# A change to a kernel

A Trainium2 kernel in raw Bass. Each change is traced through the code before it is run; then its result is given, and at the end why.

## The inputs

From the reference program:

~~~python
kernel_name = 'mk_conv_seq_d4_conv_nchw256_r2_39f99b'
~~~

The reference program's inputs, by name, type and shape:

~~~text
x: float32 [32, 128, 32, 32]
L0_conv_weight: float32 [4, 4, 32]
L0_conv_bias: float32 [4, 32]
L1_conv_ln_w: float32 [128]
L1_conv_ln_b: float32 [128]
L1_conv_W_in: float32 [512, 128]
L1_conv_conv_w: float32 [256, 4]
L1_conv_conv_b: float32 [256]
L1_conv_W_x: float32 [40, 256]
L1_conv_W_dt: float32 [256, 8]
L1_conv_b_dt: float32 [256]
L1_conv_A_log: float32 [256, 16]
L1_conv_Dp: float32 [256]
L1_conv_W_out: float32 [128, 256]
L2_conv_Wq: float32 [128, 128]
L2_conv_bq: float32 [128]
L2_conv_Wk: float32 [128, 128]
L2_conv_bk: float32 [128]
L2_conv_Wv: float32 [128, 128]
L2_conv_bv: float32 [128]
L2_conv_gamma: float32 [1]
L3_conv_theta_w: float32 [64, 128]
L3_conv_phi_w: float32 [64, 128]
L3_conv_conv_w: float32 [128, 128]
L3_conv_gamma: float32 [128]
L3_conv_beta: float32 [128]
~~~

## The kernel

This version passes the check below. Parts that the changes do not touch are left out, as marked.

~~~python
from contextlib import ExitStack
import concourse.bass as bass
from concourse import mybir
NB, C, HH, WW = 32, 128, 32, 32
L = HH * WW
F = C // 4
DI = 2 * C
NH = DI // C
NS = 16
KC = 4
DR = C // 16
CH = 512
NCH = L // CH
BCR = 2 * NS
NROW = 3 * BCR
TB = L // 128
HD = C // 2
STEPS = NCH * NS
TILES = TB
GT = 2
NG = 2 * TILES // GT
GL = GT * 128
EPS0, EPS_LN, EPS_BN = 1e-5, 1e-5, 1e-5
def build(nc, x, w0, b0, ln_w, ln_b, w_in, conv_w, conv_b, w_x, w_dt, b_dt, a_log, dp, w_out,
          w_q, b_q, w_k, b_k, w_v, b_v, gam, th_w, ph_w, cv_w, bn_g, bn_b, out):
    fp32, bf16 = mybir.dt.float32, mybir.dt.bfloat16
    ALU = mybir.AluOpType
    ACT = mybir.ActivationFunctionType
    AX = mybir.AxisListType.X
    ctx = ExitStack()
    with ctx:
        def sb(name, shape, dt=fp32):
            return ctx.enter_context(nc.sbuf_tensor(name, shape, dt))
        def pb(name, shape):
            return ctx.enter_context(nc.psum_tensor(name, shape, fp32))
        def sem(name):
            return ctx.enter_context(nc.semaphore(name))
        x2_dram = nc.dram_tensor("x2_scratch", [NB, C, L], fp32).ap()
        f_dram = nc.dram_tensor("f_scratch", [NB, C, L], fp32).ap()
        ident = sb("ident", [128, 128])
        mask32 = sb("mask32", [128, 32])
        sel = sb("sel", [128, BCR, 128], bf16)
        cent = sb("cent", [128, 128])
        avg = sb("avg", [128, 128])
        m0 = sb("m0", [128, 128])
# ... lines 46 to 88 left out
        bc = sb("bc", [128, L], bf16)
        mid = sb("mid", [128, CH], bf16)
        da = sb("da", [128, 2, NH, CH])
        dbu = sb("dbu", [128, 2, NH, CH])
        hs = sb("hs", [128, 2, NH, CH])
        hlast = sb("hlast", [128, NS, NH])
        cs = sb("cs", [128, 2, CH])
        pa = sb("pa", [128, 2, NH, CH])
        pc = sb("pc", [128, NH, CH])
        x1 = sb("x1", [128, L])
        x1g = sb("x1g", [128, L])
        qa = sb("qa", [128, L])
        ka = sb("ka", [128, L])
# ... lines 102 to 114 left out
        SLOTS = len(fbuf)
        ROUNDS = NB // (2 * SLOTS)
        psE = pb("psE", [128, 2, CH])
        psY = pb("psY", [128, NH, CH])
        psR = pb("psR", [128, CH])
        psT = pb("psT", [128, 2, CH])
        psA = pb("psA", [128, CH])
        def flat(t):
            return t[:, :, :].rearrange("p a n -> p (a n)")
        def split(t):
            return flat(t).rearrange("p (j n) -> p j n", j=TB)
        S = {}
        def s(name):
            if name not in S:
                S[name] = sem(name)
            return S[name]
        for name in ("weights_in", "consts_made", "setup_chain", "mean0", "stats_chain", "stats_act",
                     "st_centred", "st_turned", "st_copied", "st_gram",
                     "x_in", "xr_in0", "xr_in1", "x2_out", "f_out", "fin_chain", "fin_act", "pe_setup",
                     "fscaled", "fsum"):
            s(name)
        for k in range(4):
            s(f"xl{k}")
        for k in range(SLOTS):
            s(f"fl{k}")
            s(f"out{k}")
        PER = dict(
            cent_mm=NCH, xcen_ok=NCH, sq_ok=NCH, var_mm=NCH, lnv_ok=NCH, rs_ok=NCH, xn_ok=NCH,
            xi_mm=2 * NCH, xi_ok=2 * NCH, tap0=2 * NCH, conv=2 * (KC - 1) * NCH, z_mm=2 * NCH, z_ok=2 * NCH, xc_ok=2 * NCH,
            dbl_mm=NCH, dt_ok=NCH, hi_ok=NCH, r1_ok=NCH, midb_ok=NCH, mid_ok=NCH, r2_ok=NCH, low_ok=NCH,
            dpre_mm=2 * NCH, sp_abs=2 * NCH, sp_relu=2 * NCH, sp_exp=2 * NCH, sp_ln=2 * NCH,
            delta_ok=2 * NCH, du_ok=2 * NCH,
            b_mm=STEPS, c_mm=STEPS, dbu_ok=STEPS, c_ok=STEPS, da_ok=2 * STEPS, h_ok=2 * STEPS,
            hlast_ok=NS, prod=STEPS, pair=STEPS // 2, pair_mm=STEPS // 2, g_ok=NCH,
            x1_mm=NCH, x1_ok=NCH, x1g_ok=NCH,
            q_mm=1, k_mm=2, v_mm=2, q_ok=1, k_ok=2, v_ok=2,
            e_mm=16, nm_ok=16, p_ok=16, turn=32, pt_ok=32, rinv_ok=16, pn_ok=16, av_mm=NG,
            out_ok=NG, bn_ok=NG // 2,
        )
        for name in PER:
            s(name)
        def wait(eng, name, b, k):
            value = b * PER[name] + k
            if isinstance(value, int) and value <= 0:
                return
            eng.wait_ge(S[name], value)
        def at(eng, name, value):
            if isinstance(value, int) and value <= 0:
                return
            eng.wait_ge(S[name], value)
        PARAMS = [
# ... lines 166 to 176 left out
        TILE_AT = [6, 7, 11, 12, 13, 14, 15, 16]
        TILE_STEP = {16 * m + TILE_AT[t]: (m, t) for m in range(2) for t in range(TILES)}
        LATE = 4
        AT_C, AT_X, AT_Z, AT_P = 2, 5, 9, 11
        AT_R, AT_Q, AT_V = 3, 4, 6
        def cols(c):
            return slice(c * CH, (c + 1) * CH)
        mark = {}
        with nc.Block() as block:
            @block.gpsimd
            def _(pool):
                n = [0]
                def link(ins):
                    n[0] += 1
                    ins.then_inc(S["consts_made"], 1)
                    pool.wait_ge(S["consts_made"], n[0])
                link(pool.memset(ident[:, :], 0.0))
                link(pool.affine_select(out=ident[:, :], in_=ident[:, :], compare_op=ALU.not_equal, fill=1.0,
# ... lines 195 to 204 left out
                def front(fb, fc, r):
                    h = {AT_P + 3: 0, AT_P + 4: 1}.get(r)
                    if h is not None:
                        i = 2 * fc + h + 1
                        wait(pool, "sp_relu", fb, i)
                        wait(pool, "sp_ln", fb, i)
                        pool.tensor_tensor(delta[:, h, cols(fc)], delta[:, h, cols(fc)], sp_l[:, h, :], ALU.add
                                           ).then_inc(S["delta_ok"], 1)
                        wait(pool, "delta_ok", fb, i)
                        wait(pool, "xc_ok", fb, i)
                        wait(pool, "x1_mm", fb - 1, fc + 1)
                        pool.tensor_tensor(du[:, h, cols(fc)], delta[:, h, cols(fc)], xc[:, h, cols(fc)], ALU.mult
                                           ).then_inc(S["du_ok"], 1)
                def products(b, k):
                    pair, sl = k // 2, k % 2
                    wait(pool, "h_ok", b, 2 * k + 2)
                    wait(pool, "c_ok", b, k + 1)
                    c_all = cs[:, sl, :].unsqueeze(1).to_broadcast([128, NH, CH])
                    if k % 2 == 0:
                        wait(pool, "pair_mm", b, pair - 1)
                        pool.tensor_tensor(pa[:, pair % 2, :, :], hs[:, sl, :, :], c_all, ALU.mult
                                           ).then_inc(S["prod"], 1)
                    else:
                        wait(pool, "pair", b, pair)
                        pool.tensor_tensor(pc[:, :, :], hs[:, sl, :, :], c_all, ALU.mult
                                           ).then_inc(S["prod"], 1)
                    if k < NS:
                        pool.tensor_copy(hlast[:, k, :], hs[:, sl, :, CH - 1]).then_inc(S["hlast_ok"], 1)
                    if k % 2 == 1:
                        wait(pool, "prod", b, k + 1)
                        pool.tensor_tensor(pa[:, pair % 2, :, :], pa[:, pair % 2, :, :], pc[:, :, :], ALU.add
                                           ).then_inc(S["pair"], 1)
                def image(b, scan, more):
                    for c in range(NCH):
                        for r in range(NS):
                            if c == 0 and scan:
                                front(b, 1, r)
                            if c == 1 and more:
                                front(b + 1, 0, r)
                            if scan:
                                products(b, NS * c + r)
# ... lines 246 to 253 left out
            def _(dve):
# ... lines 255 to 259 left out
                def link(ins, name="stats_chain"):
                    n[0] += 1
                    ins.then_inc(S[name], 1)
                    dve.wait_ge(S[name], n[0])
# ... lines 264 to 272 left out
                def stat(m):
                    for q in range(2):
                        at(dve, "st_turned", 2 * m + q + 1)
                        at(dve, "st_gram", 2 * m + q - 1)
                        dve.tensor_copy(turned[q], psT[:, q, :]).then_inc(S["st_copied"], 1)
# ... lines 278 to 292 left out
                def cov(i, j):
                    return q0[:, 5 * i + j:5 * i + j + 1]
                def mean(i):
                    return q0[:, 5 * i + 4:5 * i + 5]
                def low(i, j):
                    return q0[:, 20 + 4 * i + j:21 + 4 * i + j]
                def inv(i, j):
                    return q0[:, 36 + 4 * i + j:37 + 4 * i + j]
                def mix(k, i):
                    return q0[:, 52 + 4 * k + i:53 + 4 * k + i]
# ... lines 303 to 350 left out
                def front(fb, fc, r):
# ... lines 352 to 358 left out
                    if r == AT_Z + 2:
                        wait(dve, "r1_ok", fb, fc + 1)
                        dve.tensor_copy(mid[2 * BCR:NROW, :], rem[2 * BCR:NROW, 0, :]).then_inc(S["mid_ok"], 1)
                    if r == AT_Z + 3:
                        wait(dve, "mid_ok", fb, fc + 1)
                        dve.tensor_tensor(rem[2 * BCR:NROW, 1, :], rem[2 * BCR:NROW, 0, :], mid[2 * BCR:NROW, :],
                                          ALU.subtract).then_inc(S["r2_ok"], 1)
                    if r == AT_Z + 4:
                        wait(dve, "r2_ok", fb, fc + 1)
                        dve.tensor_copy(bc[2 * BCR:NROW, cols(fc)], rem[2 * BCR:NROW, 1, :]).then_inc(S["low_ok"], 1)
                def normed(fb, fc):
                    wait(dve, "rs_ok", fb, fc + 1)
                    wait(dve, "xcen_ok", fb, fc + 1)
                    dve.tensor_tensor(xn[:, :], xcen[:, :], rstd[:, :], ALU.mult).then_inc(S["xn_ok"], 1)
                def rows(fb, fc):
                    wait(dve, "dbl_mm", fb, fc + 1)
                    dve.tensor_copy(dts[NROW:NROW + DR, :], psE[NROW:NROW + DR, 0, :]).then_inc(S["dt_ok"], 1)
                    wait(dve, "hi_ok", fb, fc + 1)
                    dve.tensor_tensor(rem[0:NROW, 0, :], psE[0:NROW, 0, :], bc[0:NROW, cols(fc)], ALU.subtract
                                      ).then_inc(S["r1_ok"], 1)
                def inputs(b, k):
                    ch, sl = k // NS, k % 2
                    wait(dve, "b_mm", b, k + 1)
                    if k % NS == 0:
                        wait(dve, "du_ok", b, NH * (ch + 1))
                    wait(dve, "h_ok", b, 2 * (k - 1))
                    dve.tensor_tensor(dbu[:, sl, :, :], psR[:, :].unsqueeze(1).to_broadcast([128, NH, CH]),
                                      du[:, :, cols(ch)], ALU.mult).then_inc(S["dbu_ok"], 1)
                def scans(b, k):
                    ch, n_ = divmod(k, NS)
                    sl = k % 2
                    wait(dve, "prod", b, k - 1)
                    wait(dve, "hlast_ok", b, min(k - 1, NS))
                    if ch:
                        wait(dve, "hlast_ok", b, n_ + 1)
                    wait(dve, "dbu_ok", b, k + 1)
                    for h in range(NH):
                        wait(dve, "da_ok", b, 2 * k + h + 1)
                        dve.tensor_tensor_scan(hs[:, sl, h, :], da[:, sl, h, :], dbu[:, sl, h, :],
                                               hlast[:, n_, h:h + 1] if ch else 0.0, ALU.mult, ALU.add
                                               ).then_inc(S["h_ok"], 1)
                def gate(b, ch):
                    wait(dve, "pair_mm", b, NS // 2 * (ch + 1))
                    dve.tensor_tensor(g[:, :, cols(ch)], psY[:, :, :], sz[:, :, cols(ch)], ALU.mult
                                      ).then_inc(S["g_ok"], 1)
                def normalise(a, o):
                    if o - 1 in TILE_STEP:
                        m, t = TILE_STEP[o - 1]
                        i = TILES * m + t
                        sl = i % 2
                        wait(dve, "p_ok", a, i + 1)
                        dve.reciprocal(rinv[:, sl:sl + 1], rsum[:, sl:sl + 1]).then_inc(S["rinv_ok"], 1)
                        wait(dve, "rinv_ok", a, i + 1)
                        dve.tensor_scalar(p[:, sl, :], p[:, sl, :], rinv[:, sl:sl + 1], None, ALU.mult
                                          ).then_inc(S["pn_ok"], 1)
                def query(a):
                    wait(dve, "q_mm", a, 1)
                    dve.tensor_scalar(qa[:, :], flat(psE), c_bq, None, ALU.add).then_inc(S["q_ok"], 1)
                def row_max(a, o):
                    if o in TILE_STEP:
                        m, t = TILE_STEP[o]
                        i = TILES * m + t
                        wait(dve, "e_mm", a, i + 1)
                        wait(dve, "p_ok", a, i - 1)
                        dve.tensor_reduce(nm[:, i % 2:i % 2 + 1], flat(psE), AX, ALU.max, negate=True
                                          ).then_inc(S["nm_ok"], 1)
# ... lines 425 to 444 left out
                def image(b, scan, more, att, late):
                    for c in range(NCH):
                        for r in range(NS):
                            k = NS * c + r
                            now = [(b - 1, k)] if att else []
                            if late and k < LATE:
                                now.append((b - 2, 2 * NS + k))
                            if scan:
                                inputs(b, k)
                            front_of = (b, 1) if c == 0 and scan else (b + 1, 0) if c == 1 and more else None
                            if front_of and r == AT_C + 3:
                                normed(*front_of)
                            if front_of and r == AT_Z + 2:
                                rows(*front_of)
                            for a, o in now:
                                normalise(a, o)
                            if att and k == 2:
                                gate(b - 1, 1)
                            if scan and k == NS + 2:
                                gate(b, 0)
                            if front_of and r == AT_Z:
                                front(*front_of, r)
                            if scan:
                                scans(b, k)
                            if att and k == AT_Q + 1:
                                query(b - 1)
                            if front_of and r != AT_Z:
                                front(*front_of, r)
                            for a, o in now:
                                row_max(a, o)
                                attended(a, o)
# ... lines 476 to 497 left out
                def fin(i):
                    for k in range(SLOTS):
                        at(dve, "fscaled", i * SLOTS + k + 1)
                        dve.tensor_tensor(fbuf[k], fbuf[k], xbuf[k], ALU.add).then_inc(S["fsum"], 1)
# ... lines 502 to 505 left out
            def _(act):
# ... lines 507 to 511 left out
                def centre(i, k):
                    n = i * 4 + k
                    at(act, f"xl{k}", (i + 1) * 16)
                    at(act, "st_turned", 2 * (n - 1))
                    act.activation(centred[k % 2][:, :], slots[k][:, :], ACT.Identity, bias=c_nshift,
                                   accum_out=sums[:, bass.ds(n, 1)]).then_inc(S["st_centred"], 1)
# ... lines 518 to 526 left out
                def front(fb, fc, r):
# ... lines 528 to 532 left out
                    if r == AT_C + 2:
                        wait(act, "var_mm", fb, fc + 1)
                        act.activation(lnv[:, :], psE[:, 0, :], ACT.Ln, bias=c_v).then_inc(S["lnv_ok"], 1)
                        wait(act, "lnv_ok", fb, fc + 1)
                        act.activation(rstd[:, :], lnv[:, :], ACT.Exp, scale=-0.5).then_inc(S["rs_ok"], 1)
# ... lines 538 to 549 left out
                    if r == AT_Z:
                        for h in range(NH):
                            wait(act, "conv", fb, (KC - 1) * (NH * fc + h + 1))
                            act.activation(xc[:, h, cols(fc)], xc[:, h, cols(fc)], ACT.Silu).then_inc(S["xc_ok"], 1)
                        for h in range(NH):
                            wait(act, "z_mm", fb, 2 * fc + h + 1)
                            act.activation(sz[:, h, cols(fc)], psT[:, h, :], ACT.Silu, bias=c_wb[:, NH + h:NH + h + 1]
                                           ).then_inc(S["z_ok"], 1)
                    if r == AT_Z + 1:
                        wait(act, "dbl_mm", fb, fc + 1)
                        act.activation(bc[0:NROW, cols(fc)], psE[0:NROW, 0, :], ACT.Copy).then_inc(S["hi_ok"], 1)
                        act.preload_act_table_set("natural_log_exp_and_others")
                    if r in (AT_P, AT_P + 1):
                        h = r - AT_P
                        wait(act, "dpre_mm", fb, 2 * fc + h + 1)
                        act.activation(sp_e[:, h, :], psT[:, h, :], ACT.Abs, bias=c_bdt[:, h:h + 1]
                                       ).then_inc(S["sp_abs"], 1)
                        act.activation(delta[:, h, cols(fc)], psT[:, h, :], ACT.Relu, bias=c_bdt[:, h:h + 1]
# ... lines 568 to 574 left out
                def middle(fb, fc):
                    wait(act, "r1_ok", fb, fc + 1)
                    act.activation(bc[BCR:2 * BCR, cols(fc)], rem[BCR:2 * BCR, 0, :], ACT.Copy).then_inc(S["midb_ok"], 1)
                def decay(b, k):
                    ch, n = divmod(k, NS)
                    for h in range(NH):
                        if n == 0:
                            wait(act, "delta_ok", b, NH * ch + h + 1)
                        wait(act, "h_ok", b, 2 * (k - 2) + h + 1)
                        act.activation(da[:, k % 2, h, :], delta[:, h, cols(ch)], ACT.Exp,
                                       scale=neg_a[:, h, n:n + 1]).then_inc(S["da_ok"], 1)
                def c_row(b, k):
                    wait(act, "c_mm", b, k + 1)
                    wait(act, "prod", b, k - 1)
                    act.activation(cs[:, k % 2, :], psR[:, :], ACT.Copy).then_inc(S["c_ok"], 1)
                def turned_out(a, o):
                    if o - 1 in TILE_STEP:
                        m, t = TILE_STEP[o - 1]
                        i = TILES * m + t
                        for q in range(2):
                            wait(act, "turn", a, 2 * i + q + 1)
                            if t % GT == 0:
                                wait(act, "av_mm", a, i // GT - 1)
                            act.activation(pt[:, i // GT % 2, 4 * q:4 * q + 4, 128 * (t % GT):128 * (t % GT) + 128],
                                           psT[:, q, :].rearrange("p (j i) -> p j i", j=4), ACT.Copy
                                           ).then_inc(S["pt_ok"], 1)
                def key(a, m):
                    wait(act, "k_mm", a, m + 1)
                    if m == 0:
                        act.activation(ka[:, :], flat(psT), ACT.Identity, bias=c_bk).then_inc(S["k_ok"], 1)
                    else:
                        act.activation(ka[:, :], flat(psT), ACT.Copy).then_inc(S["k_ok"], 1)
                def value(a, m):
                    wait(act, "v_mm", a, m + 1)
                    act.activation(va[:, :, :], split(psT), ACT.Copy).then_inc(S["v_ok"], 1)
                def residual(b, ch):
                    wait(act, "x1_mm", b, ch + 1)
                    act.activation(x1[:, cols(ch)], psE[:, 1, :], ACT.Identity, bias=c_c0).then_inc(S["x1_ok"], 1)
                    wait(act, "out_ok", b - 1, NG // 4 * (ch + 1))
                    act.activation(x1g[:, cols(ch)], psE[:, 1, :], ACT.Identity, bias=c_c0g).then_inc(S["x1g_ok"], 1)
                def numer(a, o):
                    if o in TILE_STEP:
                        m, t = TILE_STEP[o]
                        i = TILES * m + t
                        wait(act, "nm_ok", a, i + 1)
                        wait(act, "turn", a, 2 * (i - 1))
                        act.activation(p[:, i % 2, :], flat(psE), ACT.Exp, bias=nm[:, i % 2:i % 2 + 1],
                                       accum_out=rsum[:, i % 2:i % 2 + 1]).then_inc(S["p_ok"], 1)
                BEFORE_DECAY = (AT_C + 2, AT_Z + 1, AT_P + 1)
                def image(b, scan, more, att, late):
                    for c in range(NCH):
                        for r in range(NS):
                            k = NS * c + r
                            now = [(b - 1, k)] if att else []
                            if late and k < LATE:
                                now.append((b - 2, 2 * NS + k))
                            front_of = (b, 1) if c == 0 and scan else (b + 1, 0) if c == 1 and more else None
                            if att and r == AT_Q + 1:
                                key(b - 1, c)
                            if scan:
                                c_row(b, k)
                            if att and r == AT_V + 1:
                                value(b - 1, c)
                            for a, o in now:
                                if r == 1:
                                    turned_out(a, o)
                            if front_of and r in BEFORE_DECAY:
                                front(*front_of, r)
                            if scan and (k < STEPS - 1 or more):
                                decay(*((b, k + 1) if k < STEPS - 1 else (b + 1, 0)))
                            if att and k == AT_R:
                                residual(b - 1, 1)
                            if scan and k == NS + AT_R:
                                residual(b, 0)
                            if front_of and r not in BEFORE_DECAY and r != AT_P:
                                front(*front_of, r)
                            if front_of and r == AT_Z + 2:
                                middle(*front_of)
                            for a, o in now:
                                if r != 1:
                                    turned_out(a, o)
                            for a, o in now:
                                numer(a, o)
                            if front_of and r == AT_P:
                                front(*front_of, r)
# ... lines 660 to 674 left out
                def images(dram, i, k):
                    return dram[bass.ds(2 * (i * SLOTS + k), 2), :, :].rearrange("a c l -> c a l")
                def fin(i):
                    for k in range(SLOTS):
                        at(act, f"fl{k}", 32 * (i + 1))
                        act.activation(fbuf[k], fbuf[k], ACT.Identity, bias=c_t, scale=c_s).then_inc(S["fscaled"], 1)
                        if k:
                            store(i, k - 1)
                    store(i, SLOTS - 1)
                def store(i, k):
                    at(act, "fsum", i * SLOTS + k + 1)
                    act.dma_start(images(out, i, k), fbuf[k]).then_inc(S[f"out{k}"], 16)
# ... lines 687 to 690 left out
            def _(pe):
                def mm(dst, lhsT, rhs, start=True, stop=True):
                    return pe.matmul(dst, lhsT, rhs, start=start, stop=stop)
                def wide(dst, lhsT, rhs, rows=128):
                    for c in range(NCH):
                        last = mm(dst[0:rows, c, :], lhsT, rhs[:, c * CH:(c + 1) * CH])
                    return last
# ... lines 698 to 702 left out
                def st_turn(m, k, q):
                    at(pe, "st_centred", m + 1)
                    at(pe, "st_copied", 2 * (m - 1) + q + 1)
                    for j in range(4):
                        last = pe.transpose(psT[:, q, 128 * j:128 * j + 128],
                                            centred[k][:, (4 * q + j) * 128:(4 * q + j + 1) * 128], ident[:, :])
                    last.then_inc(S["st_turned"], 1)
                def st_gram(m, q, start=False, stop=False):
                    at(pe, "st_copied", 2 * m + q + 1)
                    for j in range(4):
                        blk = turned[q][:, 128 * j:128 * j + 128]
                        last = mm(psR[:, 0:128], blk, blk, start=start and j == 0, stop=stop and j == 3)
                    last.then_inc(S["st_gram"], 1)
                def stat(m, k, start=False):
                    for q in range(2):
                        st_turn(m + 1, 1 - k, q)
                        st_gram(m, q, start=start and q == 0)
# ... lines 720 to 736 left out
                pe.transpose(psY[:, 1, 0:128], m0[:, :], ident[:, :])
                mm(psY[:, 0, 0:1], m0[:, :], c_mean).then_inc(S["pe_setup"], 1)
                pe.wait_ge(S["stats_chain"], mark["m0_rows"])
                mm(psT[:, 0, 0:128], m0_rows[:, :], cent[:, :])
                mm(psT[:, 1, 0:1], cent[:, :], c_c0).then_inc(S["pe_setup"], 1)
                pe.wait_ge(S["stats_chain"], mark["m0_done"])
                def front(what, fb, fc, att):
                    if what == "centre":
                        at(pe, "x_in", 16 * (fb + 1))
                        wait(pe, "sp_relu", fb, 2 * fc)
                        if att:
                            wait(pe, "pt_ok", *att["turned7"])
                        mm(psT[:, 0, :], m0c[:, :], xin[:, cols(fc)]).then_inc(S["cent_mm"], 1)
                    if what == "gates":
                        if att:
# ... lines 752 to 754 left out
                        for h in range(NH):
                            mm(psT[:, h, :], w_in_t[:, DI + C * h:DI + C * h + C], xn[:, :]).then_inc(S["z_mm"], 1)
                    if what == "steps":
                        wait(pe, "dt_ok", fb, fc + 1)
                        wait(pe, "z_ok", fb, 2 * fc + 2)
                        for h in range(NH):
                            mm(psT[:, h, :], w_dt_t[NROW:NROW + DR, C * h:C * h + C], dts[NROW:NROW + DR, :]
                               ).then_inc(S["dpre_mm"], 1)
                    if what == "variance":
                        wait(pe, "sq_ok", fb, fc + 1)
                        if att:
                            wait(pe, "p_ok", *att["tile7"])
                        mm(psE[:, 0, :], avg[:, :], sq[:, :]).then_inc(S["var_mm"], 1)
                    if what == "inner":
                        wait(pe, "xn_ok", fb, fc + 1)
                        if att:
                            wait(pe, "k_ok", *att["k"])
                        for h in range(NH):
                            mm(psT[:, h, :], w_in_t[:, C * h:C * h + C], xn[:, :]).then_inc(S["xi_mm"], 1)
                    if what == "rows":
                        wait(pe, "xc_ok", fb, 2 * fc + 2)
                        if att:
                            wait(pe, "p_ok", *att["tile1"])
                        for h in range(NH):
                            last = mm(psE[0:NROW + DR, 0, :], w_x_t[:, h, :], xc[:, h, cols(fc)],
                                      start=(h == 0), stop=(h == NH - 1))
                        last.then_inc(S["dbl_mm"], 1)
                def b_row(b, k):
                    ch, n_ = divmod(k, NS)
                    if n_ == 0:
                        wait(pe, "low_ok", b, ch + 1)
                        wait(pe, "midb_ok", b, ch + 1)
                    wait(pe, "c_ok", b, k)
                    mm(psR[:, :], sel[0:NROW, n_, :], bc[0:NROW, cols(ch)]).then_inc(S["b_mm"], 1)
                def c_row(b, k):
                    ch, n_ = divmod(k, NS)
                    wait(pe, "dbu_ok", b, k + 1)
                    mm(psR[:, :], sel[0:NROW, NS + n_, :], bc[0:NROW, cols(ch)]).then_inc(S["c_mm"], 1)
                def sum_states(b, k):
                    pr, h = k // 2 - 1, k % 2
                    ch, q = divmod(pr, NS // 2)
                    if q == 0 and h == 0:
                        wait(pe, "g_ok", b, ch)
                    wait(pe, "pair", b, pr + 1)
                    last = mm(psY[:, h, :], ident[:, :], pa[:, pr % 2, h, :], start=(q == 0), stop=(q == NS // 2 - 1))
                    if h == 1:
                        last.then_inc(S["pair_mm"], 1)
                def skip_term(b, ch, h):
                    wait(pe, "xc_ok", b, NH * ch + h + 1)
                    mm(psY[:, h, :], dp_diag[:, h, :], xc[:, h, cols(ch)], start=False, stop=False)
                def residual(b, ch, front, late):
                    wait(pe, "g_ok", b, ch + 1)
                    at(pe, f"xr_in{ch}", 16 * (b + 1))
                    if late:
                        wait(pe, "p_ok", *late)
                    mm(psE[:, 1, :], m0[:, :], xres[:, cols(ch)], stop=False)
                    for h in range(NH):
                        last = mm(psE[:, 1, :], w_out_t[:, h, :], g[:, h, cols(ch)], start=False, stop=(h == NH - 1))
                    last.then_inc(S["x1_mm"], 1)
                def energy(a, m, t, front, scan):
# ... lines 815 to 818 left out
                        wait(pe, "k_ok", a, m + 1)
                        if m == 1 and front:
                            wait(pe, "lnv_ok", front[0], front[1] + 1)
                        if m == 1 and scan:
                            wait(pe, "x1g_ok", a + 1, 1)
                    if t == 2 and front:
                        for name in ("hi_ok", "dt_ok", "r1_ok"):
                            wait(pe, name, front[0], front[1] + 1)
                    wait(pe, "p_ok", a, i)
                    for c in range(NCH):
                        last = mm(psE[:, c, :], queries[:, 128 * t:128 * t + 128], ka[:, cols(c)])
                    last.then_inc(S["e_mm"], 1)
                def turn(a, m, t, front):
# ... lines 832 to 843 left out
                def values(a, m, t, half):
                    i = (TILES * m + t) // GT
                    if half == 0:
                        wait(pe, "out_ok", a, i)
                    wait(pe, "pt_ok", a, 2 * GT * (i + 1) - 1 + half)
                    for j in range(TB // 2 * half, TB // 2 * (half + 1)):
                        last = mm(psA[:, 0:GL], va[:, j, :], pt[:, i % 2, j, :], start=(j == 0), stop=(j == TB - 1))
                    if half:
                        last.then_inc(S["av_mm"], 1)
                def project(a, m, c, front, other):
# ... lines 854 to 864 left out
                    if m == 0:
                        if c == 0 and front:
                            wait(pe, "lnv_ok", front[0], front[1] + 1)
                        if c == 1:
                            wait(pe, "x1g_ok", a, NCH)
                        last = mm(psE[:, c, :], w_q_t[:, :], x1[:, cols(c)])
                        if c == NCH - 1:
                            last.then_inc(S["q_mm"], 1)
                def project_values(a, m, front):
                    if front:
                        wait(pe, "xi_ok", front[0], 2 * front[1] + 2)
                    wait(pe, "k_ok", a, m + 1)
                    src, w = ((x1, w_v_t), (x2, cv_t))[m]
                    for j in range(TB):
                        last = mm(split(psT)[:, j, :], src[:, 128 * j:128 * j + 128], w[:, :])
                    last.then_inc(S["v_mm"], 1)
                ORDER = [
# ... lines 882 to 898 left out
                FRONT = ("centre", "variance", "inner", "gates", "rows", "steps")
                def image(b, scan, more, att, late):
                    for c in range(NCH):
                        if c == 0:
                            front_of = (b, 1) if scan else None
                            old = (b - 2, 1) if late else None
                        else:
                            front_of = (b + 1, 0) if more else None
                            old = (b - 1, 0) if att else None
                        beside = {}
                        if old:
                            beside.update(turned7=(old[0], 16 * old[1] + 16), tile7=(old[0], 8 * old[1] + 8))
                        if att:
                            beside.update(k=(b - 1, c + 1), turned1=(b - 1, 16 * c + 4), tile1=(b - 1, 8 * c + 2))
                        for r in range(NS):
                            k = NS * c + r
                            now = [(b - 1, k)] if att else []
                            if late and k < LATE:
                                now.append((b - 2, 2 * NS + k))
                            need = beside if (old if r in (AT_C, AT_R) else att) else None
                            def work(names):
                                for what in names.split():
                                    if what in FRONT:
                                        if front_of:
                                            front(what, *front_of, need)
                                    elif what == "add":
                                        if scan and k >= 2:
                                            sum_states(b, k)
                                        elif att and k < 2:
                                            sum_states(b - 1, STEPS + k)
                                    elif what in ("skip0", "skip1"):
                                        if scan:
                                            skip_term(b, c, int(what == "skip1"))
                                    elif what == "residual":
                                        if att and c == 0:
                                            residual(b - 1, 1, front_of, (b - 2, 16) if late else None)
                                        if scan and c == 1:
                                            residual(b, 0, front_of, (b - 1, 8) if att else None)
                                    elif what in ("project0", "project1"):
                                        if att:
                                            project(b - 1, c, int(what == "project1"), front_of, late if c == 0 else scan)
                                    elif what == "project_values":
                                        if att:
                                            project_values(b - 1, c, front_of)
                                    for a, o in now:
                                        if what == "energy" and o in TILE_STEP:
                                            energy(a, *TILE_STEP[o], front_of, scan)
                                        if what == "turn" and o - 1 in TILE_STEP:
                                            turn(a, *TILE_STEP[o - 1], front_of)
                                        for half in range(2):
                                            last_tile = o - 2 - (half if what == "weigh" else 0)
                                            if (what == "weigh" or what == "weigh_rest" and half) and last_tile in TILE_STEP and TILE_STEP[last_tile][1] % GT == GT - 1:
                                                values(a, *TILE_STEP[last_tile], half)
                            before, between, after = ORDER[r]
                            work(before)
                            if scan:
                                c_row(b, k)
                            work(between)
                            if scan and (k < STEPS - 1 or more):
                                b_row(*((b, k + 1) if k < STEPS - 1 else (b + 1, 0)))
                            work(after)
                for what in FRONT:
                    front(what, 0, 0, None)
# ... lines 962 to 970 left out
            def _(sp):
                for dst, src in PARAMS:
                    sp.dma_start(dst, src).then_inc(S["weights_in"], 16)
                def load_stat(i, k):
                    at(sp, "st_centred", i * 4 + k - 3)
                    sp.dma_start(slots[k][:, :], x[bass.ds(i * 4 + k, 1), :, :].rearrange("a c l -> c (a l)")
                                 ).then_inc(S[f"xl{k}"], 16)
# ... lines 978 to 982 left out
                at(sp, "st_centred", NB)
                def load_x(b):
                    sp.dma_start(xin[:, :], x[bass.ds(b, 1), :, :].rearrange("a c l -> c (a l)")).then_inc(S["x_in"], 16)
                def load_residual(b, c):
                    sp.dma_start(xres[:, cols(c)], x[bass.ds(b, 1), :, cols(c)].rearrange("a c l -> c (a l)")
                                 ).then_inc(S[f"xr_in{c}"], 16)
                def image(b, scan, more, att, late):
                    if late:
                        wait(sp, "bn_ok", b - 2, NG // 2)
                        sp.dma_start(f_dram[bass.ds(b - 2, 1), :, :].rearrange("a c l -> c (a l)"), fa[:, :]
                                     ).then_inc(S["f_out"], 16)
                    if att and scan:
                        wait(sp, "x1_mm", b - 1, 2)
                        load_residual(b, 1)
                    if more:
                        wait(sp, "cent_mm", b, 2)
                        load_x(b + 1)
                    if scan:
                        wait(sp, "x1_mm", b, 1)
                        if more:
                            load_residual(b + 1, 0)
                    if att:
                        wait(sp, "out_ok", b - 1, NG // 2)
                        sp.dma_start(x2_dram[bass.ds(b - 1, 1), :, :].rearrange("a c l -> c (a l)"), x2[:, :]
                                     ).then_inc(S["x2_out"], 16)
                def images(dram, i, k):
                    return dram[bass.ds(2 * (i * SLOTS + k), 2), :, :].rearrange("a c l -> c a l")
                def load_fin(i):
                    for k in range(SLOTS):
                        at(sp, f"out{k}", 16 * i)
                        sp.dma_start(fbuf[k], images(f_dram, i, k)).then_inc(S[f"fl{k}"], 16)
                        sp.dma_start(xbuf[k], images(x2_dram, i, k)).then_inc(S[f"fl{k}"], 16)
                load_x(0)
                load_residual(0, 0)
                load_residual(0, 1)
                image(0, True, True, False, False)
                image(1, True, True, True, False)
                with sp.Fori(2, NB - 1) as b:
                    image(b, True, True, True, True)
                image(NB - 1, True, False, True, True)
                wait(sp, "x1_mm", NB, 0)
                at(sp, "f_out", 16 * 2 * SLOTS)
                at(sp, "x2_out", 16 * 2 * SLOTS)
# ... lines 1026 to 1034 left out
def kernel(x, L0_conv_weight, L0_conv_bias, L1_conv_ln_w, L1_conv_ln_b, L1_conv_W_in, L1_conv_conv_w, L1_conv_conv_b,
# ... lines 1036 to 1041 left out
    def col(v):
        return np.asarray(v).reshape(C, 1)
    def halves(v):
        v = np.asarray(v).reshape(NH, C, -1).transpose(1, 0, 2)
        return v
# ... lines 1047 to 1059 left out
    aps = {k: nc.dram_tensor(k, v.shape, mybir.dt.from_np(v.dtype), kind="ExternalInput").ap() for k, v in arrays.items()}
    out = nc.dram_tensor("out", (NB, C, L), mybir.dt.float32, kind="ExternalOutput").ap()
# ... lines 1062 to 1065 left out
~~~

## The check

Each version is built for the chip and then run in the instruction-level simulator with its race detector on. The run must end, and the outputs must be finite and agree with the reference within bounds. A version can fail by a data race, a semaphore race, a deadlock, NaN or inf, wrong values, a read of memory that it has not written, or a refusal by the build. The simulator fills memory that was never written with NaN and refuses most reads of bytes that still belong to an earlier tile.

## Change 1, to the kernel above

~~~diff
--- before.py
+++ after.py
@@ -20,6 +20,7 @@
 GT = 2
 NG = 2 * TILES // GT
 GL = GT * 128
+RING = 4
 EPS0, EPS_LN, EPS_BN = 1e-5, 1e-5, 1e-5
 def build(nc, x, w0, b0, ln_w, ln_b, w_in, conv_w, conv_b, w_x, w_dt, b_dt, a_log, dp, w_out,
           w_q, b_q, w_k, b_k, w_v, b_v, gam, th_w, ph_w, cv_w, bn_g, bn_b, out):
@@ -36,6 +37,7 @@
         def sem(name):
             return ctx.enter_context(nc.semaphore(name))
         x2_dram = nc.dram_tensor("x2_scratch", [NB, C, L], fp32).ap()
+        c_dram = nc.dram_tensor("c_scratch", [NCH, NS, CH], fp32).ap()
         f_dram = nc.dram_tensor("f_scratch", [NB, C, L], fp32).ap()
         ident = sb("ident", [128, 128])
         mask32 = sb("mask32", [128, 32])
@@ -92,7 +94,8 @@
         dbu = sb("dbu", [128, 2, NH, CH])
         hs = sb("hs", [128, 2, NH, CH])
         hlast = sb("hlast", [128, NS, NH])
-        cs = sb("cs", [128, 2, CH])
+        cs = sb("cs", [128, RING, 2, CH])
+        crow = sb("crow", [BCR, CH])
         pa = sb("pa", [128, 2, NH, CH])
         pc = sb("pc", [128, NH, CH])
         x1 = sb("x1", [128, L])
@@ -131,8 +134,10 @@
         for name in ("weights_in", "consts_made", "setup_chain", "mean0", "stats_chain", "stats_act",
                      "st_centred", "st_turned", "st_copied", "st_gram",
                      "x_in", "xr_in0", "xr_in1", "x2_out", "f_out", "fin_chain", "fin_act", "pe_setup",
-                     "fscaled", "fsum"):
+                     "fscaled", "fsum", "c_stored"):
             s(name)
+        for k in range(RING):
+            s(f"cl{k}")
         for k in range(4):
             s(f"xl{k}")
         for k in range(SLOTS):
@@ -141,10 +146,10 @@
         PER = dict(
             cent_mm=NCH, xcen_ok=NCH, sq_ok=NCH, var_mm=NCH, lnv_ok=NCH, rs_ok=NCH, xn_ok=NCH,
             xi_mm=2 * NCH, xi_ok=2 * NCH, tap0=2 * NCH, conv=2 * (KC - 1) * NCH, z_mm=2 * NCH, z_ok=2 * NCH, xc_ok=2 * NCH,
-            dbl_mm=NCH, dt_ok=NCH, hi_ok=NCH, r1_ok=NCH, midb_ok=NCH, mid_ok=NCH, r2_ok=NCH, low_ok=NCH,
+            dbl_mm=NCH, dt_ok=NCH, hi_ok=NCH, crow_ok=NCH, r1_ok=NCH, midb_ok=NCH, mid_ok=NCH, r2_ok=NCH, low_ok=NCH,
             dpre_mm=2 * NCH, sp_abs=2 * NCH, sp_relu=2 * NCH, sp_exp=2 * NCH, sp_ln=2 * NCH,
             delta_ok=2 * NCH, du_ok=2 * NCH,
-            b_mm=STEPS, c_mm=STEPS, dbu_ok=STEPS, c_ok=STEPS, da_ok=2 * STEPS, h_ok=2 * STEPS,
+            b_mm=STEPS, dbu_ok=STEPS, da_ok=2 * STEPS, h_ok=2 * STEPS,
             hlast_ok=NS, prod=STEPS, pair=STEPS // 2, pair_mm=STEPS // 2, g_ok=NCH,
             x1_mm=NCH, x1_ok=NCH, x1g_ok=NCH,
             q_mm=1, k_mm=2, v_mm=2, q_ok=1, k_ok=2, v_ok=2,
@@ -218,8 +223,8 @@
                 def products(b, k):
                     pair, sl = k // 2, k % 2
                     wait(pool, "h_ok", b, 2 * k + 2)
-                    wait(pool, "c_ok", b, k + 1)
-                    c_all = cs[:, sl, :].unsqueeze(1).to_broadcast([128, NH, CH])
+                    at(pool, f"cl{pair % RING}", (b * (STEPS // 2 // RING) + pair // RING + 1) * 16)
+                    c_all = cs[:, pair % RING, sl, :].unsqueeze(1).to_broadcast([128, NH, CH])
                     if k % 2 == 0:
                         wait(pool, "pair_mm", b, pair - 1)
                         pool.tensor_tensor(pa[:, pair % 2, :, :], hs[:, sl, :, :], c_all, ALU.mult
@@ -373,7 +378,7 @@
                 def rows(fb, fc):
                     wait(dve, "dbl_mm", fb, fc + 1)
                     dve.tensor_copy(dts[NROW:NROW + DR, :], psE[NROW:NROW + DR, 0, :]).then_inc(S["dt_ok"], 1)
-                    wait(dve, "hi_ok", fb, fc + 1)
+                    wait(dve, "crow_ok", fb, fc + 1)
                     dve.tensor_tensor(rem[0:NROW, 0, :], psE[0:NROW, 0, :], bc[0:NROW, cols(fc)], ALU.subtract
                                       ).then_inc(S["r1_ok"], 1)
                 def inputs(b, k):
@@ -558,6 +563,8 @@
                     if r == AT_Z + 1:
                         wait(act, "dbl_mm", fb, fc + 1)
                         act.activation(bc[0:NROW, cols(fc)], psE[0:NROW, 0, :], ACT.Copy).then_inc(S["hi_ok"], 1)
+                        at(act, "c_stored", (fb * NCH + fc) * 16)
+                        act.activation(crow[:, :], psE[0:BCR, 0, :], ACT.Copy).then_inc(S["crow_ok"], 1)
                         act.preload_act_table_set("natural_log_exp_and_others")
                     if r in (AT_P, AT_P + 1):
                         h = r - AT_P
@@ -583,10 +590,6 @@
                         wait(act, "h_ok", b, 2 * (k - 2) + h + 1)
                         act.activation(da[:, k % 2, h, :], delta[:, h, cols(ch)], ACT.Exp,
                                        scale=neg_a[:, h, n:n + 1]).then_inc(S["da_ok"], 1)
-                def c_row(b, k):
-                    wait(act, "c_mm", b, k + 1)
-                    wait(act, "prod", b, k - 1)
-                    act.activation(cs[:, k % 2, :], psR[:, :], ACT.Copy).then_inc(S["c_ok"], 1)
                 def turned_out(a, o):
                     if o - 1 in TILE_STEP:
                         m, t = TILE_STEP[o - 1]
@@ -631,8 +634,6 @@
                             front_of = (b, 1) if c == 0 and scan else (b + 1, 0) if c == 1 and more else None
                             if att and r == AT_Q + 1:
                                 key(b - 1, c)
-                            if scan:
-                                c_row(b, k)
                             if att and r == AT_V + 1:
                                 value(b - 1, c)
                             for a, o in now:
@@ -784,12 +785,8 @@
                     if n_ == 0:
                         wait(pe, "low_ok", b, ch + 1)
                         wait(pe, "midb_ok", b, ch + 1)
-                    wait(pe, "c_ok", b, k)
+                    wait(pe, "dbu_ok", b, k)
                     mm(psR[:, :], sel[0:NROW, n_, :], bc[0:NROW, cols(ch)]).then_inc(S["b_mm"], 1)
-                def c_row(b, k):
-                    ch, n_ = divmod(k, NS)
-                    wait(pe, "dbu_ok", b, k + 1)
-                    mm(psR[:, :], sel[0:NROW, NS + n_, :], bc[0:NROW, cols(ch)]).then_inc(S["c_mm"], 1)
                 def sum_states(b, k):
                     pr, h = k // 2 - 1, k % 2
                     ch, q = divmod(pr, NS // 2)
@@ -822,7 +819,7 @@
                         if m == 1 and scan:
                             wait(pe, "x1g_ok", a + 1, 1)
                     if t == 2 and front:
-                        for name in ("hi_ok", "dt_ok", "r1_ok"):
+                        for name in ("hi_ok", "crow_ok", "dt_ok", "r1_ok"):
                             wait(pe, name, front[0], front[1] + 1)
                     wait(pe, "p_ok", a, i)
                     for c in range(NCH):
@@ -951,8 +948,6 @@
                                                 values(a, *TILE_STEP[last_tile], half)
                             before, between, after = ORDER[r]
                             work(before)
-                            if scan:
-                                c_row(b, k)
                             work(between)
                             if scan and (k < STEPS - 1 or more):
                                 b_row(*((b, k + 1) if k < STEPS - 1 else (b + 1, 0)))
@@ -986,7 +981,27 @@
                 def load_residual(b, c):
                     sp.dma_start(xres[:, cols(c)], x[bass.ds(b, 1), :, cols(c)].rearrange("a c l -> c (a l)")
                                  ).then_inc(S[f"xr_in{c}"], 16)
+                def store_c(b, ch):
+                    wait(sp, "crow_ok", b, ch + 1)
+                    sp.dma_start(c_dram[ch, :, :], crow[NS:BCR, :]).then_inc(S["c_stored"], 16)
+                def load_c(b, pair):
+                    ch, q = divmod(pair, NS // 2)
+                    free = b * STEPS + 2 * (pair - RING) + 2
+                    if q == 0:
+                        at(sp, "c_stored", (b * NCH + ch + 1) * 16)
+                        free = (b * RING + 1) * (STEPS // RING) + 2 * (pair - RING) + 2 - STEPS // RING
+                    at(sp, "prod", free)
+                    sp.dma_start(cs[:, pair % RING, :, :].rearrange("p a n -> p (a n)"),
+                                 c_dram[ch:ch + 1, 2 * q:2 * q + 2, :].rearrange("c a n -> c (a n)").to_broadcast([128, 2 * CH])
+                                 ).then_inc(S[f"cl{pair % RING}"], 16)
                 def image(b, scan, more, att, late):
+                    def ahead(*pairs):
+                        for pair in pairs:
+                            if scan and pair < STEPS // 2:
+                                load_c(b, pair)
+                            elif scan and more:
+                                load_c(b + 1, pair - STEPS // 2)
+                    ahead(2, 3, 4)
                     if late:
                         wait(sp, "bn_ok", b - 2, NG // 2)
                         sp.dma_start(f_dram[bass.ds(b - 2, 1), :, :].rearrange("a c l -> c (a l)"), fa[:, :]
@@ -997,6 +1012,10 @@
                     if more:
                         wait(sp, "cent_mm", b, 2)
                         load_x(b + 1)
+                    ahead(5, 6)
+                    if scan:
+                        store_c(b, 1)
+                    ahead(7, 8, 9, 10, 11, 12)
                     if scan:
                         wait(sp, "x1_mm", b, 1)
                         if more:
@@ -1005,6 +1024,10 @@
                         wait(sp, "out_ok", b - 1, NG // 2)
                         sp.dma_start(x2_dram[bass.ds(b - 1, 1), :, :].rearrange("a c l -> c (a l)"), x2[:, :]
                                      ).then_inc(S["x2_out"], 16)
+                    ahead(13, 14)
+                    if more:
+                        store_c(b + 1, 0)
+                    ahead(15, 16, 17)
                 def images(dram, i, k):
                     return dram[bass.ds(2 * (i * SLOTS + k), 2), :, :].rearrange("a c l -> c a l")
                 def load_fin(i):
@@ -1015,6 +1038,9 @@
                 load_x(0)
                 load_residual(0, 0)
                 load_residual(0, 1)
+                store_c(0, 0)
+                load_c(0, 0)
+                load_c(0, 1)
                 image(0, True, True, False, False)
                 image(1, True, True, True, False)
                 with sp.Fori(2, NB - 1) as b:
~~~

### Trace

1. Hunks in order.
- `RING = 4` is new, as is DRAM `c_scratch` [2,16,512] fp32.
- `cs` becomes [128,4,2,512]; SBUF `crow` [32,512] is new.
- New semaphores are `c_stored`, `cl0..cl3` and `crow_ok` (per image 2). `c_mm` and `c_ok` go.
- Pool `products` waits on `cl{pair%4}` and reads `cs[:, pair % RING, sl, :]`.
- DVE `rows` waits on `crow_ok` in place of `hi_ok`.
- ACT `front` gains a copy of `psE[0:BCR, 0, :]` into `crow`; ACT `c_row` and its call go.
- PE `b_row` waits `dbu_ok` k instead of `c_ok` k; PE `c_row` and its call go. `energy` also waits on `crow_ok`.
- SP gains `store_c`, `load_c`, `ahead` and their calls.

2. Shapes and values. The old C row was `sel[0:NROW, NS + n_, :]` against `bc`, so C of state n is row 16+n of the 32-row group, assuming `sel` (its fill is left out) sums the three copies. The new path stores `crow[NS:BCR, :]`, partitions 16..31, into `c_dram[ch]`, [16,512] on both sides. `load_c` takes rows 2q and 2q+1 as [1,1024], broadcast to 128 partitions, into 1024 contiguous elements of a slot. Step k=2·pair+sl reads half `sl`, state 2q+sl. For k=21, pair 10 gives ch 1, q 2, sl 1, hence state 5 = 21-16. The values are plain fp32 copies. A repeated DMA source is legal, and the ACT copy reads PSUM and writes SBUF from partition 0. Every byte of `cs` that is read is written by a load first.

3. Ring counts. An image has 16 pairs, so each slot gets 4 loads. Pool waits (4b + pair//4 + 1)·16. Pair 0 of image 0 waits 16, pair 13 of image 5 waits (20+3+1)·16=384 on `cl1`, and pair 15 of image 31 waits 128·16=2048. Each equals the number of loads issued so far on that slot. Does the odd expression for q==0 give a different reuse point? STEPS is 32 and STEPS//RING is 8: (4b+1)·8 + 2(pair-4) + 2 - 8 = 32b + 2·pair - 6. The other branch gives 32b + 2(pair-4) + 2, the same number. For image 1 pair 0 it is 26, which is both products of image 0 pair 12, the previous user of slot 0. Pair 0 of image 0 gives -6, skipped. A slot is therefore refilled only after both of its readers, and those readers had waited on the slot's semaphore, so no two DMAs are in flight on one `cl`. That meets the rule on the Trainium skill's DMA page of one semaphore per in-flight slot.

4. `crow` and `c_dram`. ACT waits `c_stored` ≥ (2fb+fc)·16 before overwriting `crow`, so all earlier stores have landed. `store_c(b,ch)` waits `crow_ok` 2b+ch+1. Loads with q==0 wait (2b+ch+1)·16; later loads of that chunk follow on the same sequencer, after that wait. Can a store overwrite rows still being read? `store_c(b+1,0)` follows `load_c(b,14)`, which waited `prod` ≥ 32b+22. Pool reached that count only after waiting for pairs 0..7. `store_c(b,1)` follows `load_c(b,6)`, with `prod` ≥ 32b+6, past every chunk-1 load of image b-1. Both overwrites are ordered.

5. Is `bc` complete when DVE `rows` no longer waits `hi_ok`? The `hi_ok` copy and the `crow` copy are consecutive ACT instructions, and DVE waits only on the later. The PSUM page of the Trainium skill calls the ScalarE queue strict FIFO, and engine-attached updates fire on completion. The existing code leans on this too: `centre` on PE waits `sp_relu` alone before overwriting `psT[:, 0, :]`, though the earlier `sp_abs` instruction read it as well. The later wait covers the earlier write.

6. PSUM banks. The `crow` copy reads psE bank 0, partitions 0..31. DVE's `dts` copy, which waits only `dbl_mm`, reads partitions 96..103, a different quadrant, so it does not collide. The DVE subtract over 0..95 waits `crow_ok`. PE's next write to that bank in `energy` waits `crow_ok` and `r1_ok` (its first lines are left out). In image 0 the next write is `variance` for (1,0) at about k=18, after `dbu_ok` waits that follow DVE's r1 at k=11.

7. psR now has one writer and one reader. `b_row(b,k)` waits `dbu_ok` 32b+k, so DVE has finished row k-1; DVE waits `b_mm` k+1. For k=0 the wait covers the whole previous image.

8. Waits lost with `c_row`: ACT on `c_mm` and `prod`, Pool and PE on `c_ok`. `prod` guarded only the old `cs`. ACT's link to PE survives: `decay` waits `h_ok`, which follows `dbu_ok`, which follows `b_mm`. So at k=26 of image b, where ACT rewrites `bc` chunk 0, scans to step 24 are done and chunk 0's last `b_row` (k=15) has finished. For `bc` chunk 1 at k=10, scans to step 8 of image b are done. `sz` chunk 0 is rewritten at k=25, after `h_ok` of step 23, which follows the gate at k=18.
PE's link to ACT: does `residual(0,1)` in image 1, which has no `late`, still follow ACT's two reads of `psE[:, 1, :]` at k=19 of image 0? It waits `g_ok` from DVE at k=2, behind DVE's `da_ok` waits for image 1, and ACT issued those activations after k=19. It does.

9. Can SP's serial order block? In image b, pairs 0 and 1 are loaded beforehand; `ahead(2,3,4)` needs `prod` 32b-2, 32b and 32b+2. Then come `bn_ok` of b-2 (its late steps sit at k<4), `x1_mm` at about k=3 and `cent_mm` at about k=2. Pool already holds pairs up to 4, steps to 9, so these arrive. `attended` is left out; `LATE = 4` places its tail there.
`ahead(5,6)` needs 32b+4 and 32b+6. `store_c(b,1)` needs ACT at k=10, which needs scans through step 8 and so `prod` 7, while pairs to 6 give 14 steps. Loads 7..12 need up to 32b+18, with pair 8 loaded before pair 12 waits on it. `x1_mm` (b,1) needs the gate at k=18, and `out_ok` of the first half comes near k=20; pairs to 12 cover steps to 25.
Loads 13 and 14 need 20 and 22. `store_c(b+1,0)` needs ACT at k=26, hence scans to 24, with pairs to 14 covering step 29. Then 15, 16 and 17 need 24, 26 and 28.

10. The ends. ACT's `crow` wait at (b,1) needs `store_c(b,0)`, issued in the previous image or the prologue. In the prologue `store_c(0,0)` waits only on ACT's first front. In image 31 `more` is false, so pairs 16 and 17 issue nothing.

11. Space. `cs` grows by 12 KiB and `crow` adds 2 KiB per partition; the allocations in lines 46-88 and 102-114 are left out, so the total cannot be formed. Semaphores rise by four net, roughly 100 in all by the printed lists, below the 256 on the core, of which some are reserved.

12. Weighing. No fault appears in ordering, counts, banks or progress. The riskiest new access is the DMA refill of a `cs` slot while Pool multiplies; `at(sp, "prod", free)` with 32b+2·pair-6 closes it. What remains is unseen SBUF room and transitive ordering in hidden lines. The forecast is a pass.

Verdict before the run: it passes the check (chance of passing: 83 in 100).

### Result

The version passed the check. It also gave the right result on a Trainium2 chip.

## Why change 1 passed

A near version failed with a data race:

~~~text
PsumBankConflict: PSUM bank conflict (core 0): DVE READ(psE) and the earlier Activation READ(psE) both use PSUM bank 0, partitions 0-31, and nothing orders them: the earlier instruction is Activation instruction #52 and engine DVE is only synchronized with Activation instructions through #51.
Prior Instruction I-4189 : ACT Activation out=[dt.float32@crow_set:[[512, 32], [1, 512]]] in=[dt.float32@psE_set:[[1024, 32], [1, 512]], 0, 1, 0] func=ActivationFunctionType.Copy  update:S[crow_ok]++1
[cut]
~~~

From that version to this one:

~~~diff
--- before.py
+++ after.py
@@ -379,5 +379,5 @@
                     wait(dve, "dbl_mm", fb, fc + 1)
                     dve.tensor_copy(dts[NROW:NROW + DR, :], psE[NROW:NROW + DR, 0, :]).then_inc(S["dt_ok"], 1)
-                    wait(dve, "hi_ok", fb, fc + 1)
+                    wait(dve, "crow_ok", fb, fc + 1)
                     dve.tensor_tensor(rem[0:NROW, 0, :], psE[0:NROW, 0, :], bc[0:NROW, cols(fc)], ALU.subtract
                                       ).then_inc(S["r1_ok"], 1)
~~~

The most exposed place is `psE` bank 0 on partitions 0-31. ACT now reads it twice in a row: the copy into `bc[0:NROW, cols(fc)]`, which signals `hi_ok`, then the copy into `crow[:, :]`, which signals `crow_ok`. DVE's subtract in `rows` reads `psE[0:NROW, 0, :]`, the same bank and quadrant. `wait(dve, "crow_ok", fb, fc + 1)` holds it until the second copy is done. Since ACT's queue is strict FIFO, that one wait also covers the `bc` write.

The near version differs in that line alone: it waited on `hi_ok`. Its message names the unordered ACT instruction, #52 writing `crow_set` and updating `crow_ok`, and says DVE is synchronized only through #51, which fits the `hi_ok` copy. The DVE instruction is not named; the subtract is the likely one, because the `dts` copy reads only partitions 96-103.

The deciding rule is in the message and in the Trainium skill's PSUM page, which agree: two engines may not be in one bank and quadrant at once, even when both only read. On a chip that page reports wrong data and an error; the near version's chip behaviour is not run.

The old kernel had no `crow` copy, so `hi_ok` marked ACT's last read of those rows before the subtract.

The trace in hindsight. The forecast was right. Step 6 decided it with "The DVE subtract over 0..95 waits `crow_ok`", and step 5 showed that the same wait still covers the `bc` write. The pass settles, for the simulator, the doubt over SBUF room in step 11, and SP's serial order in step 9. Those two, together with step 2 on `sel` and step 6 on `energy`, rested on left-out lines. The run on the chip gave the right result as well.

To carry over. When a second read of a PSUM bank is added on one engine, check that every other engine touching that bank and quadrant next, readers included, is ordered after the last of those reads and not only after the earlier one.
